# A change to a kernel

A Trainium2 kernel in Tile. Each change is traced through the code before it is run; then its result is given, and at the end why.

## The kernel

This version passes the check below. Lines that stand in the diff are not repeated here, as marked.

~~~python
from contextlib import ExitStack
import concourse.bass as bass
import concourse.tile as tile
from concourse import mybir
from concourse.bass import ts
from concourse.masks import make_identity
from concourse._compat import with_exitstack
F32 = mybir.dt.float32
AF = mybir.ActivationFunctionType
ALU = mybir.AluOpType
AX = mybir.AxisListType
PSUM = bass.MemoryType.PSUM
DRAM = bass.MemoryType.DRAM
P = 128
T = 512
NB = T // P
# ... lines 17 to 22 stand in the diff
def kernel_body(
    ctx: ExitStack,
    tc: tile.TileContext,
    x: bass.AP,
    w_in_t: bass.AP,
    w_conv: bass.AP,
    b_conv: bass.AP,
    w_dt_t: bass.AP,
    b_dt: bass.AP,
    w_bc_t: bass.AP,
    a_log: bass.AP,
    w_out_t: bass.AP,
    router_t: bass.AP,
    score_bias: bass.AP,
    gate_up_t: bass.AP,
    down_t: bass.AP,
    sh_gate_t: bass.AP,
    sh_up_t: bass.AP,
    sh_down_t: bass.AP,
    out: bass.AP,
):
    nc = tc.nc
    L, D = x.shape
    KD = D // P
    DI = w_dt_t.shape[0]
    M = DI // P
    NS = a_log.shape[1]
    TAPS = w_conv.shape[1]
    H = TAPS - 1
# ... lines 52 to 71 stand in the diff
        nc.vector.tensor_scalar_add(rstd, mv[:, :, 1], EPS)
        nc.scalar.activation(rstd, rstd, AF.Sqrt)
        nc.vector.reciprocal(rstd, rstd)
        for b, row in enumerate(rows):
# ... lines 76 to 81 stand in the diff
        p2 = c1.enter_context(tc.tile_pool(name="p2", bufs=2))
# ... lines 83 to 89 stand in the diff
            nc.sync.dma_start(t, x[ts(c, T), :].rearrange("(b p) d -> p b d", p=P))
            x_in[c] = t
        load_x(0)
        w_in = wp.tile([P, KD, 2 * DI], F32, tag="w_in", name="w_in")
        nc.sync.dma_start(w_in, w_in_t.rearrange("(k p) o -> p k o", p=P))
        wcv = wp.tile([P, M, TAPS], F32, tag="wcv", name="wcv")
        nc.sync.dma_start(wcv, w_conv.rearrange("(m p) k -> p m k", p=P))
        bcv = wp.tile([P, M], F32, tag="bcv", name="bcv")
        bdt = wp.tile([P, M], F32, tag="bdt", name="bdt")
        with nc.allow_non_contiguous_dma(reason="two small vectors"):
            nc.sync.dma_start(bcv, b_conv.rearrange("(m p) -> p m", p=P))
            nc.sync.dma_start(bdt, b_dt.rearrange("(m p) -> p m", p=P))
        w_bc = wp.tile([P, M, 2 * NS], F32, tag="w_bc", name="w_bc")
        nc.sync.dma_start(w_bc, w_bc_t.rearrange("(k p) o -> p k o", p=P))
        w_dt = wp.tile([P, M, DI], F32, tag="w_dt", name="w_dt")
        nc.sync.dma_start(w_dt, w_dt_t.rearrange("(k p) o -> p k o", p=P))
        aneg = wp.tile([P, M, NS], F32, tag="aneg", name="aneg")
        nc.sync.dma_start(aneg, a_log.rearrange("(m p) n -> p m n", p=P))
        w_out = wp.tile([P, M, D], F32, tag="w_out", name="w_out")
# ... lines 109 to 114 stand in the diff
        nc.vector.memset(hlast, 0.0)
        u_of, z_of, dt_of, bc_of, y_of = {}, {}, {}, {}, {}
        def front(c):
            xT = p1.tile([P, KD, T], F32, tag="xT", name=f"xT_{c}")
            u = p2.tile([P, M, T], F32, tag="u", name=f"u_{c}")
# ... lines 120 to 132 stand in the diff
                        )
                    nc.scalar.copy(xT[:, k, :], pt)
# ... lines 135 to 169 stand in the diff
                        start=(k == 0), stop=(k == M - 1),
                    )
                bc = p2.tile([2 * NS, T], F32, tag="bc", name=f"bc_{c}", bufs=1)
                nc.scalar.copy(bc, pb[: 2 * NS, :])
                bcd = dram.tile([2 * NS, T], F32, tag="bcd", name=f"bcd_{c}")
                nc.sync.dma_start(bcd, bc)
# ... lines 176 to 182 stand in the diff
                            start=(k == 0), stop=(k == M - 1),
                        )
                    nc.scalar.activation(
                        dt[:, m, :], pd, AF.Relu, bias=bdt[:, m : m + 1]
                    )
                    nc.scalar.activation(
                        e[:, m, :], pd, AF.Abs, bias=bdt[:, m : m + 1]
                    )
# ... lines 191 to 433 stand in the diff
    import concourse.tile as _tile
    from concourse import mybir as _mybir
    from concourse.bass_utils import run_bass_kernel_spmd as _run
    a = {k: np.asarray(v) for k, v in inputs.items()}
    x = a["L0_attn_x"]
    w_bc = np.stack([a["L0_attn_W_B"], a["L0_attn_W_C"]], axis=1)
    w_bc = w_bc.reshape(-1, w_bc.shape[-1])
    ins = {
        "x": x.reshape(-1, x.shape[-1]),
        "w_in_t": a["L0_attn_W_in"].T,
        "w_conv": a["L0_attn_W_conv"][:, 0, :],
        "b_conv": a["L0_attn_b_conv"],
        "w_dt_t": a["L0_attn_W_dt"].T,
        "b_dt": a["L0_attn_b_dt"],
        "w_bc_t": w_bc.T,
        "a_log": a["L0_attn_A_log"],
        "w_out_t": a["L0_attn_W_out"].T,
        "router_t": a["L0_ffn_router_weight"].T,
        "score_bias": a["L0_ffn_e_score_bias"],
        "gate_up_t": a["L0_ffn_gate_up_proj"].transpose(0, 2, 1),
        "down_t": a["L0_ffn_down_proj"].transpose(0, 2, 1),
        "sh_gate_t": a["L0_ffn_shared_gate_w"].T,
        "sh_up_t": a["L0_ffn_shared_up_w"].T,
        "sh_down_t": a["L0_ffn_shared_down_w"].T,
    }
    nc = _bacc.Bacc("TRN2", target_bir_lowering=False, num_devices=1)
    arrays, args = {}, []
    for name, v in ins.items():
        v = np.ascontiguousarray(v)
        arrays[f"in_{name}_dram"] = v
        args.append(
            nc.dram_tensor(
                f"in_{name}_dram", v.shape, _mybir.dt.from_np(v.dtype), kind="ExternalInput"
            ).ap()
        )
    shape = ins["x"].shape
    args.append(
        nc.dram_tensor(
            "out_0_dram", shape, _mybir.dt.from_np(np.dtype("float32")), kind="ExternalOutput"
        ).ap()
    )
    with _tile.TileContext(nc) as tc:
        kernel_body(tc, *args)
    r = _run(nc, [arrays], core_ids=[0])
    return r.results[0]["out_0_dram"].reshape(x.shape)
~~~

## The check

Each version is built for the chip and then run in the instruction-level simulator with its race detector on. The run must end, and the outputs must be finite and agree with the reference within bounds. A version can fail by a data race, a semaphore race, a deadlock, NaN or inf, wrong values, a read of memory that it has not written, or a refusal by the build. The simulator fills memory that was never written with NaN and refuses most reads of bytes that still belong to an earlier tile. Tile gives a tile its slot at its first write; tiles of one tag take their slots in the order in which the code first writes them, while other ready work may be reordered; a deadlock over slots is found when the kernel is built.

## Change 1, to the kernel above

~~~diff
--- before.py
+++ after.py
@@ -17,6 +17,8 @@
 EPS = 1e-5
 NORM_MIN = 1e-12
 TOP_K = 6
+BIG = 1610612736.0
+I32 = mybir.dt.int32
 PAD = -1.2345678e33
 GONE = -3.0e38
 @with_exitstack
@@ -52,20 +54,33 @@
     NC = L // T
     E = router_t.shape[1]
     IS = sh_gate_t.shape[1]
-    NG = 2
-    EG = 4
+    NSH = IS // P
+    ID = D
+    WT = D + 1
+    RW = WT + E
+    LANES = 2
+    SLOTS = L * TOP_K // P + E - 1
+    SLOTS += SLOTS % 2
+    DUMMY = float(SLOTS * P)
+    QC = -(-SLOTS // P)
+    full = [max(0, ((c + 1) * T * TOP_K // P - (E - 1)) // 2 * 2) for c in range(NC)]
+    full[NC - 1] = SLOTS
     const = ctx.enter_context(tc.tile_pool(name="const", bufs=1))
-    keep = ctx.enter_context(tc.tile_pool(name="keep", bufs=1))
-    stat = ctx.enter_context(tc.tile_pool(name="stat", bufs=2))
+    stat = ctx.enter_context(tc.tile_pool(name="stat", bufs=1))
+    q1 = ctx.enter_context(tc.tile_pool(name="q1", bufs=1))
+    q2 = ctx.enter_context(tc.tile_pool(name="q2", bufs=2))
     dram = ctx.enter_context(tc.tile_pool(name="dram", bufs=2, space=DRAM))
+    dr1 = ctx.enter_context(tc.tile_pool(name="dr1", bufs=1, space=DRAM))
+    ps_m = ctx.enter_context(tc.tile_pool(name="ps_m", bufs=2, space=PSUM))
+    def bank(name):
+        return ps_m.tile([P, T], F32, tag="mm", name=name)
     ident = const.tile([P, P], F32, tag="ident", name="ident")
     make_identity(nc, ident)
-    x1 = keep.tile([P, L // P, D], F32, tag="x1", name="x1")
     def layernorm(rows, name):
         n = len(rows)
         mv = stat.tile([P, n, 2], F32, tag="mv", name=f"mv_{name}")
         for b, row in enumerate(rows):
-            st = stat.tile([P, 6], F32, tag="bn", name=f"bn_{name}_{b}")
+            st = stat.tile([P, 6], F32, tag="bn", name=f"bn_{name}_{b}", bufs=2)
             nc.vector.bn_stats(st, row)
             nc.vector.bn_aggr(mv[:, b, :], st)
         rstd = stat.tile([P, n], F32, tag="rstd", name=f"rstd_{name}")
@@ -76,6 +91,382 @@
             nc.vector.tensor_scalar(
                 row, row, mv[:, b, 0:1], rstd[:, b : b + 1], ALU.subtract, ALU.mult
             )
+    def load_expert_constants():
+        nc.sync.dma_start(rw, router_t.rearrange("(k p) e -> p k e", p=P))
+        nc.sync.dma_start(sbias, score_bias.partition_broadcast(P))
+        nc.sync.dma_start(sg_w, sh_gate_t.rearrange("(k p) i -> p k i", p=P))
+        nc.sync.dma_start(su_w, sh_up_t.rearrange("(k p) i -> p k i", p=P))
+        nc.sync.dma_start(sd_w, sh_down_t.rearrange("(k p) d -> p k d", p=P))
+        nc.gpsimd.tensor_scalar_mul(sd_w, sd_w, 0.5)
+    rw = const.tile([P, KD, E], F32, tag="rw", name="rw")
+    sbias = const.tile([P, E], F32, tag="sbias", name="sbias")
+    sg_w = const.tile([P, KD, IS], F32, tag="sg_w", name="sg_w")
+    su_w = const.tile([P, KD, IS], F32, tag="su_w", name="su_w")
+    sd_w = const.tile([P, NSH, D], F32, tag="sd_w", name="sd_w")
+    ones = const.tile([P, P], F32, tag="ones", name="ones")
+    nc.vector.memset(ones, 1.0)
+    upto = const.tile([P, P], F32, tag="upto", name="upto")
+    nc.gpsimd.affine_select(
+        upto, ones, pattern=[[1, P]], compare_op=ALU.is_ge, fill=0.0,
+        base=0, channel_multiplier=-1,
+    )
+    rows_i = const.tile([P, L // P + 1], I32, tag="rows_i", name="rows_i")
+    nc.gpsimd.iota(rows_i, pattern=[[P, L // P + 1]], base=0, channel_multiplier=1)
+    place_i = const.tile([P, QC], I32, tag="place_i", name="place_i")
+    nc.gpsimd.iota(place_i, pattern=[[P * P, QC]], base=0, channel_multiplier=P)
+    place = const.tile([P, QC], F32, tag="place", name="place")
+    nc.vector.tensor_copy(place, place_i)
+    expert_i = const.tile([P, E], I32, tag="expert_i", name="expert_i")
+    nc.gpsimd.iota(expert_i, pattern=[[1, E]], base=0, channel_multiplier=0)
+    expert_no = const.tile([P, E], F32, tag="expert_no", name="expert_no")
+    nc.vector.tensor_copy(expert_no, expert_i)
+    blank = const.tile([P, RW], F32, tag="blank", name="blank")
+    nc.vector.memset(blank, 0.0)
+    nc.vector.tensor_copy(blank[:, ID : ID + 1].bitcast(I32), rows_i[:, L // P : L // P + 1])
+    run = const.tile([P, E], F32, tag="run", name="run")
+    given = const.tile([P, E], F32, tag="given", name="given")
+    done = const.tile([P, E], F32, tag="done", name="done")
+    opened = const.tile([P, E], F32, tag="opened", name="opened")
+    total = const.tile([P, 2], F32, tag="total", name="total")
+    lst = const.tile([P, 2, QC], F32, tag="lst", name="lst")
+    for t in (run, given, done, opened, total, lst):
+        nc.vector.memset(t, 0.0)
+    xs = dr1.tile([(SLOTS + 1) * P, RW], F32, tag="xs", name="xs")
+    acc = [dr1.tile([L + P, D], F32, tag=f"acc{i}", name=f"acc_{i}") for i in range(LANES)]
+    def blanked():
+        def rows(lo, hi):
+            def step():
+                nc.sync.dma_start(
+                    xs[lo * P : hi * P, :].rearrange("(j p) f -> p j f", p=P),
+                    blank.unsqueeze(1).to_broadcast([P, hi - lo, RW]),
+                )
+            return step
+        def sums(i):
+            def step():
+                lo = 0 if i else L // P
+                nc.sync.dma_start(
+                    acc[i][lo * P :, :].rearrange("(j p) f -> p j f", p=P),
+                    blank[:, :D].unsqueeze(1).to_broadcast([P, L // P + 1 - lo, D]),
+                )
+            return step
+        cuts = list(range(0, SLOTS, 28)) + [SLOTS + 1]
+        return [
+            *(rows(a, b) for a, b in zip(cuts[:-1], cuts[1:])),
+            *(sums(i) for i in range(LANES)),
+        ]
+    row_of, puts, adds = {}, [], []
+    def prepare(c):
+        row = row_of[c]
+        x1T = q1.tile([P, KD, T], F32, tag="x1T", name=f"x1T_{c}")
+        prob = stat.tile([P, NB, E], F32, tag="prob", name=f"prob_{c}")
+        mask = stat.tile([P, NB, E], F32, tag="mask", name=f"mask_{c}")
+        def transposed():
+            for k in range(KD):
+                pt = bank(f"pt_{c}_{k}")
+                for b in range(NB):
+                    nc.tensor.transpose(pt[:, ts(b, P)], row[:, b, ts(k, P)], ident)
+                nc.scalar.copy(x1T[:, k, :], pt)
+            nc.vector.tensor_copy(
+                row[:, :, ID : ID + 1].bitcast(I32),
+                rows_i[:, c * NB : (c + 1) * NB].unsqueeze(2),
+            )
+        def routed():
+            pr = bank(f"pr_{c}")
+            lg = pr[:, : NB * E].rearrange("p (b e) -> p b e", e=E)
+            for b in range(NB):
+                for k in range(KD):
+                    nc.tensor.matmul(
+                        lg[:, b, :], x1T[:, k, ts(b, P)], rw[:, k, :],
+                        start=(k == 0), stop=(k == KD - 1),
+                    )
+            mx = stat.tile([P, NB], F32, tag="mx", name=f"mx_{c}")
+            nc.vector.tensor_reduce(mx, lg, AX.X, ALU.max)
+            nc.vector.tensor_sub(
+                prob, lg, mx.unsqueeze(2).to_broadcast([P, NB, E])
+            )
+            nc.scalar.activation(prob, prob, AF.Exp)
+            sm = stat.tile([P, NB], F32, tag="sm", name=f"sm_{c}")
+            nc.vector.tensor_reduce(sm, prob, AX.X, ALU.add)
+            nc.vector.reciprocal(sm, sm)
+            nc.vector.tensor_mul(
+                prob, prob, sm.unsqueeze(2).to_broadcast([P, NB, E])
+            )
+        def picked():
+            score = stat.tile([P, NB, E + 2], F32, tag="score", name=f"score_{c}")
+            left = stat.tile([P, NB, E + 2], F32, tag="left", name=f"left_{c}")
+            top = stat.tile([P, NB, 8], F32, tag="top", name=f"top_{c}")
+            nc.vector.memset(score[:, :, E:], PAD)
+            nc.vector.tensor_add(
+                score[:, :, :E], prob, sbias.unsqueeze(1).to_broadcast([P, NB, E])
+            )
+            for b in range(NB):
+                nc.vector.max(top[:, b, :], score[:, b, :E])
+            nc.vector.memset(top[:, :, TOP_K:], PAD)
+            for b in range(NB):
+                nc.vector.match_replace(
+                    left[:, b, :], top[:, b, :], score[:, b, :], GONE
+                )
+            nc.vector.tensor_tensor(
+                mask, left[:, :, :E], score[:, :, :E], ALU.not_equal
+            )
+            nc.vector.tensor_mul(prob, mask, prob)
+            sm = stat.tile([P, NB], F32, tag="psm", name=f"psm_{c}")
+            nc.vector.tensor_reduce(sm, prob, AX.X, ALU.add)
+            nc.vector.tensor_scalar(sm, sm, NORM_MIN, 2.0, ALU.max, ALU.mult)
+            nc.vector.reciprocal(sm, sm)
+            nc.vector.tensor_mul(
+                row[:, :, WT:RW], prob, sm.unsqueeze(2).to_broadcast([P, NB, E])
+            )
+        at = stat.tile([P, NB, 8], I32, tag="at", name=f"at_{c}")
+        def sm_tile(what, shape=None):
+            return stat.tile(shape or [P, E], F32, tag=what, name=f"{what}_{c}")
+        def ranked():
+            before = sm_tile("before", [P, NB, E])
+            nc.vector.tensor_copy(before[:, 0, :], run)
+            for b in range(1, NB):
+                nc.vector.tensor_add(before[:, b, :], before[:, b - 1, :], mask[:, b - 1, :])
+            nc.vector.tensor_add(run, before[:, NB - 1, :], mask[:, NB - 1, :])
+            pk = bank(f"pk_{c}")
+            flat = pk[:, : NB * E]
+            nc.tensor.matmul(
+                flat, upto, mask.rearrange("p b e -> p (b e)"), start=True, stop=False
+            )
+            nc.tensor.matmul(
+                flat, ones, before.rearrange("p b e -> p (b e)"), start=False, stop=True
+            )
+            pc = bank(f"pc_{c}")
+            nc.tensor.matmul(pc[:, :E], ones, run, start=True, stop=True)
+            up, down = sm_tile("up"), sm_tile("down")
+            half = (P - 1) / 2.0
+            nc.vector.tensor_scalar(up, pc[:, :E], half, BIG, ALU.add, ALU.add)
+            nc.vector.tensor_scalar_add(up, up, -BIG)
+            if c < NC - 1:
+                nc.vector.tensor_scalar(down, pc[:, :E], -half, BIG, ALU.add, ALU.add)
+                nc.vector.tensor_scalar_add(down, down, -BIG)
+            else:
+                nc.vector.tensor_copy(down, up)
+            new, end, start = sm_tile("new"), sm_tile("end"), sm_tile("start")
+            nc.vector.tensor_sub(new, up, given)
+            nc.vector.tensor_tensor_scan(
+                end, ones[:, :E], new, total[:, 0:1], ALU.mult, ALU.add
+            )
+            nc.vector.tensor_sub(start, end, new)
+            off, delta = sm_tile("off"), sm_tile("delta")
+            nc.vector.tensor_sub(off, start, given)
+            nc.vector.scalar_tensor_tensor(
+                delta, opened, float(P), start, ALU.add, ALU.subtract
+            )
+            key = sm_tile("key", [P, NB, E])
+            pk3 = flat.rearrange("p (b e) -> p b e", e=E)
+            def wide(t):
+                return t.unsqueeze(1).to_broadcast([P, NB, E])
+            nc.vector.tensor_tensor(key, pk3, wide(given), ALU.is_le)
+            nc.vector.tensor_mul(key, key, wide(delta))
+            nc.vector.tensor_add(key, key, wide(off))
+            nc.vector.tensor_add(key, key, pk3)
+            nc.vector.tensor_mul(key, key, mask)
+            best = sm_tile("best", [P, NB, 8])
+            for b in range(NB):
+                nc.vector.max(best[:, b, :], key[:, b, :])
+            nc.vector.tensor_scalar_add(at, best, -1.0)
+            part, fin = sm_tile("part"), sm_tile("fin")
+            nc.vector.tensor_sub(part, given, done)
+            nc.vector.tensor_sub(fin, down, done)
+            fend, fstart = sm_tile("fend"), sm_tile("fstart")
+            nc.vector.tensor_tensor_scan(
+                fend, ones[:, :E], fin, total[:, 1:2], ALU.mult, ALU.add
+            )
+            nc.vector.tensor_sub(fstart, fend, fin)
+            base, first = sm_tile("base_e"), sm_tile("first")
+            nc.vector.tensor_sub(base, start, part)
+            nc.vector.scalar_tensor_tensor(
+                base, base, -DUMMY, fstart, ALU.add, ALU.subtract
+            )
+            nc.vector.scalar_tensor_tensor(first, part, 0.0, delta, ALU.is_gt, ALU.mult)
+            hot, one, val = (sm_tile(w, [P, QC, E]) for w in ("hot", "one", "val"))
+            for q in range(QC):
+                at_q = place[:, q : q + 1]
+                nc.vector.tensor_scalar(one[:, q, :], fend, at_q, None, ALU.is_le)
+                nc.vector.scalar_tensor_tensor(
+                    hot[:, q, :], fstart, at_q, one[:, q, :], ALU.is_le, ALU.subtract
+                )
+                nc.vector.scalar_tensor_tensor(
+                    one[:, q, :], fstart, at_q, hot[:, q, :], ALU.is_equal, ALU.mult
+                )
+                nc.vector.scalar_tensor_tensor(
+                    val[:, q, :], base, at_q, hot[:, q, :], ALU.add, ALU.mult
+                )
+            def wide_q(t):
+                return t.unsqueeze(1).to_broadcast([P, QC, E])
+            nc.vector.tensor_mul(one, one, wide_q(first))
+            nc.vector.tensor_add(val, val, one)
+            nc.vector.tensor_mul(hot, hot, wide_q(expert_no))
+            got = sm_tile("got", [P, 2, QC])
+            nc.vector.tensor_reduce(got[:, 0, :], val, AX.X, ALU.add)
+            nc.vector.tensor_reduce(got[:, 1, :], hot, AX.X, ALU.add)
+            nc.vector.tensor_add(lst, lst, got)
+            li = stat.tile([P, 2, QC], I32, tag="li", name=f"li_{c}")
+            nc.vector.tensor_scalar_add(li[:, 0, :], lst[:, 0, :], DUMMY)
+            nc.vector.tensor_copy(li[:, 1, :], lst[:, 1, :])
+            order = dram.tile([2, QC * P], I32, tag="order", name=f"order_{c}")
+            with nc.allow_non_contiguous_dma(reason="two short lists"):
+                nc.sync.dma_start(order.rearrange("v (q p) -> p v q", p=P), li)
+            order_of[c] = order
+            moved = sm_tile("moved")
+            nc.vector.scalar_tensor_tensor(
+                moved, end, -float(P), opened, ALU.add, ALU.subtract
+            )
+            nc.vector.scalar_tensor_tensor(moved, new, 0.0, moved, ALU.is_gt, ALU.mult)
+            nc.vector.tensor_add(opened, opened, moved)
+            nc.vector.tensor_copy(given, up)
+            nc.vector.tensor_copy(done, down)
+            nc.vector.tensor_copy(total[:, 0:1], end[:, E - 1 : E])
+            nc.vector.tensor_copy(total[:, 1:2], fend[:, E - 1 : E])
+        def put(b):
+            def step():
+                for k in range(TOP_K):
+                    i = nc.gpsimd.indirect_dma_start(
+                        out=xs,
+                        out_offset=bass.IndirectOffsetOnAxis(ap=at[:, b, k : k + 1], axis=0),
+                        in_=row[:, b, :],
+                        in_offset=None,
+                    )
+                    for j in puts:
+                        tc.declare_no_dep(i.ins, j, reason="rows of their own")
+                    puts.append(i.ins)
+            return step
+        hms = []
+        def shared(i):
+            def step():
+                pg = bank(f"spg_{c}_{i}")
+                for k in range(KD):
+                    nc.tensor.matmul(
+                        pg, sg_w[:, k, ts(i, P)], x1T[:, k, :],
+                        start=(k == 0), stop=(k == KD - 1),
+                    )
+                gt = q1.tile([P, T], F32, tag="sg", name=f"sg_{c}_{i}")
+                nc.scalar.activation(gt, pg, AF.Tanh, scale=0.5)
+                hm = q2.tile([P, T], F32, tag="shm", name=f"shm_{c}_{i}")
+                nc.vector.scalar_tensor_tensor(hm, gt, 1.0, pg, ALU.add, ALU.mult)
+                pu = bank(f"spu_{c}_{i}")
+                for k in range(KD):
+                    nc.tensor.matmul(
+                        pu, su_w[:, k, ts(i, P)], x1T[:, k, :],
+                        start=(k == 0), stop=(k == KD - 1),
+                    )
+                nc.vector.tensor_mul(hm, hm, pu)
+                hms.append(hm)
+            return step
+        def based():
+            base = q1.tile([P, NB, D], F32, tag="base", name=f"base_{c}")
+            for h in range(NB // 2):
+                po = bank(f"spo_{c}_{h}").rearrange("p (b d) -> p b d", d=D)
+                for b in range(2):
+                    for i in range(NSH):
+                        nc.tensor.matmul(
+                            po[:, b, :], hms[i][:, ts(2 * h + b, P)], sd_w[:, i, :],
+                            start=(i == 0), stop=(i == NSH - 1),
+                        )
+                nc.vector.tensor_add(
+                    base[:, 2 * h : 2 * h + 2, :], po, row[:, 2 * h : 2 * h + 2, :D]
+                )
+            i = nc.sync.dma_start(
+                acc[0][ts(c, T), :].rearrange("(b p) d -> p b d", p=P), base
+            )
+            for j in adds:
+                tc.declare_no_dep(i.ins, j, reason="rows of earlier chunks")
+        return [
+            transposed, routed, picked, ranked, *(put(b) for b in range(NB)),
+            *(shared(i) for i in range(NSH)), based,
+        ]
+    order_of, values = {}, {}
+    def loaded(c, j):
+        if (j - full[c - 1] if c else j) % 4 == 0:
+            n = min(4, full[c] - j)
+            v = [
+                nc.values_load_multi_w_load_instructions(
+                    order_of[c][w : w + 1, j : j + n],
+                    engines=[mybir.EngineType.SP], min_val=0, max_val=most,
+                    skip_runtime_bounds_check_because="the lists hold rows and experts",
+                )[1]
+                for w, most in enumerate((SLOTS * P, E - 1))
+            ]
+            for i in range(n):
+                values[j + i] = v[0][i], v[1][i]
+        xt = q2.tile([P, 2, D + 1], F32, tag="xt", name=f"xt_{j}")
+        wt = q2.tile([P, 2], F32, tag="wt", name=f"wt_{j}")
+        gu, dn = [], []
+        for i in range(2):
+            r, e = values[j + i]
+            rows = xs[bass.ds(r, P), :]
+            nc.sync.dma_start(xt[:, i, :], rows[:, : D + 1])
+            with nc.allow_non_contiguous_dma(reason="one weight a row"):
+                nc.sync.dma_start(wt[:, i : i + 1], xs[bass.ds(r, P), bass.ds(e + WT, 1)])
+            t = q2.tile([P, KD, 2 * P], F32, tag="gu", name=f"gu_{j + i}", bufs=4)
+            nc.sync.dma_start(
+                t, gate_up_t[bass.ds(e, 1), :, :].rearrange("o (k p) i -> p (o k) i", p=P)
+            )
+            gu.append(t)
+            t = q2.tile([P, D], F32, tag="dn", name=f"dn_{j + i}", bufs=4)
+            nc.sync.dma_start(t, down_t[bass.ds(e, 1), :, :].rearrange("o p d -> p (o d)"))
+            dn.append(t)
+        return xt, wt, gu, dn
+    def turned(j, xt):
+        pt = bank(f"pt_{j}")
+        pt4 = pt.rearrange("p (i k t) -> p i k t", i=2, k=KD)
+        for i in range(2):
+            for k in range(KD):
+                nc.tensor.transpose(pt4[:, i, k, :], xt[:, i, ts(k, P)], ident)
+        xT = q2.tile([P, 2, KD, P], F32, tag="xsT", name=f"xsT_{j}")
+        nc.scalar.copy(xT.rearrange("p i k t -> p (i k t)"), pt)
+        return xT
+    def middle(j, xT, gu):
+        pg = bank(f"pg_{j}").rearrange("p (h i t) -> p h i t", h=2, i=2)
+        for h in range(2):
+            for i in range(2):
+                for k in range(KD):
+                    nc.tensor.matmul(
+                        pg[:, h, i, :], gu[i][:, k, ts(h, P)], xT[:, i, k, :],
+                        start=(k == 0), stop=(k == KD - 1),
+                    )
+        gt = q2.tile([P, 2, P], F32, tag="gt", name=f"gt_{j}")
+        nc.scalar.activation(gt, pg[:, 0, :, :], AF.Tanh, scale=0.5)
+        hm = q2.tile([P, 2, P], F32, tag="hm", name=f"hm_{j}")
+        nc.vector.scalar_tensor_tensor(gt, gt, 1.0, pg[:, 0, :, :], ALU.add, ALU.mult)
+        nc.vector.tensor_mul(hm, gt, pg[:, 1, :, :])
+        return hm
+    def outer(j, hm, dn, wt, xt):
+        po = bank(f"po_{j}").rearrange("p (i d) -> p i d", i=2)
+        yt = q2.tile([P, 2, D], F32, tag="yt", name=f"yt_{j}")
+        for i in range(2):
+            nc.tensor.matmul(po[:, i, :], hm[:, i, :], dn[i], start=True, stop=True)
+        for i in range(2):
+            nc.scalar.mul(yt[:, i, :], po[:, i, :], wt[:, i : i + 1])
+            a = nc.gpsimd.indirect_dma_start(
+                out=acc[i % LANES],
+                out_offset=bass.IndirectOffsetOnAxis(
+                    ap=xt[:, i, ID : ID + 1].bitcast(I32), axis=0
+                ),
+                in_=yt[:, i, :],
+                in_offset=None,
+                compute_op=ALU.add,
+            )
+            adds.append(a.ins)
+    def tiles(c):
+        js = list(range(full[c - 1] if c else 0, full[c], 2))
+        st = {}
+        def stage(i):
+            def step():
+                if i < len(js):
+                    st[i] = loaded(c, js[i])
+                if 0 <= i - 1 < len(js):
+                    j, k = js[i - 1], i - 1
+                    xt, wt, gu, dn = st.pop(k)
+                    xT = turned(j, xt)
+                    hm = middle(j, xT, gu)
+                    outer(j, hm, dn, wt, xt)
+            return step
+        return [stage(i) for i in range(len(js) + 1)] if js else []
     with ExitStack() as c1:
         wp = c1.enter_context(tc.tile_pool(name="w1", bufs=1))
         p1 = c1.enter_context(tc.tile_pool(name="p1", bufs=1))
@@ -83,7 +474,6 @@
         p3 = c1.enter_context(tc.tile_pool(name="p3", bufs=3))
         ps_y = c1.enter_context(tc.tile_pool(name="ps_y", bufs=1, space=PSUM))
         ps_a = c1.enter_context(tc.tile_pool(name="ps_a", bufs=2, space=PSUM))
-        ps_m = c1.enter_context(tc.tile_pool(name="ps_m", bufs=2, space=PSUM))
         x_in = {}
         def load_x(c):
             t = p3.tile([P, NB, D], F32, tag="x", name=f"x_{c}")
@@ -109,6 +499,10 @@
         nc.sync.dma_start(w_out, w_out_t.rearrange("(k p) o -> p k o", p=P))
         nc.scalar.activation(aneg, aneg, AF.Exp)
         nc.vector.tensor_scalar_mul(aneg, aneg, -1.0)
+        taps = wp.tile([P, M, TAPS, P], F32, tag="taps", name="taps")
+        for m in range(M):
+            for k in range(TAPS):
+                nc.gpsimd.tensor_scalar_mul(taps[:, m, k, :], ident, wcv[:, m, k : k + 1])
         xin = wp.tile([P, M, H + T], F32, tag="xin", name="xin")
         nc.vector.memset(xin[:, :, T : T + H], 0.0)
         hlast = wp.tile([P, NS, M], F32, tag="hlast", name="hlast")
@@ -120,13 +514,12 @@
             z = p2.tile([P, M, T], F32, tag="z", name=f"z_{c}")
             dt = p2.tile([P, M, T], F32, tag="dt", name=f"dt_{c}")
             e = p1.tile([P, M, T], F32, tag="e", name=f"e_{c}")
-            ln = p1.tile([P, M, T], F32, tag="ln", name=f"ln_{c}")
             u_of[c], z_of[c], dt_of[c] = u, z, dt
             if c + 1 < NC:
                 load_x(c + 1)
             def transposed():
                 for k in range(KD):
-                    pt = ps_m.tile([P, T], F32, tag="mm", name=f"pxt_{c}_{k}")
+                    pt = bank(f"pxt_{c}_{k}")
                     for b in range(NB):
                         nc.tensor.transpose(
                             pt[:, ts(b, P)], x_in[c][:, b, ts(k, P)], ident
@@ -135,35 +528,35 @@
                 nc.gpsimd.tensor_copy(xin[:, :, 0:H], xin[:, :, T : T + H])
             def projected(m):
                 def step():
-                    px = ps_m.tile([P, T], F32, tag="mm", name=f"px_{c}_{m}")
+                    px = bank(f"px_{c}_{m}")
                     for k in range(KD):
                         nc.tensor.matmul(
                             px, w_in[:, k, ts(m, P)], xT[:, k, :],
                             start=(k == 0), stop=(k == KD - 1),
                         )
                     nc.scalar.copy(xin[:, m, H:], px)
-                    nc.scalar.activation(
-                        u[:, m, :], px, AF.Identity,
-                        bias=bcv[:, m : m + 1], scale=wcv[:, m, H : H + 1],
-                    )
-                    pz = ps_m.tile([P, T], F32, tag="mm", name=f"pz_{c}_{m}")
+                    pz = bank(f"pz_{c}_{m}")
                     for k in range(KD):
                         nc.tensor.matmul(
                             pz, w_in[:, k, ts(M + m, P)], xT[:, k, :],
                             start=(k == 0), stop=(k == KD - 1),
                         )
                     nc.scalar.copy(z[:, m, :], pz)
-                    for k in range(H):
-                        nc.vector.scalar_tensor_tensor(
-                            u[:, m, :], xin[:, m, k : k + T], wcv[:, m, k : k + 1],
-                            u[:, m, :], ALU.mult, ALU.add,
-                        )
+                    pv = bank(f"pv_{c}_{m}")
+                    for k in range(TAPS):
+                        nc.tensor.matmul(
+                            pv, taps[:, m, k, :], xin[:, m, k : k + T],
+                            start=(k == 0), stop=(k == TAPS - 1),
+                        )
+                    nc.scalar.activation(
+                        u[:, m, :], pv, AF.Identity, bias=bcv[:, m : m + 1]
+                    )
                 return step
             def gated():
                 nc.scalar.activation(u, u, AF.Silu)
                 nc.scalar.activation(z, z, AF.Silu)
             def b_and_c():
-                pb = ps_m.tile([P, T], F32, tag="mm", name=f"pb_{c}")
+                pb = bank(f"pb_{c}")
                 for k in range(M):
                     nc.tensor.matmul(
                         pb[: 2 * NS, :], w_bc[:, k, :], u[:, k, :],
@@ -176,7 +569,7 @@
                 bc_of[c] = bcd
             def stepped(m):
                 def step():
-                    pd = ps_m.tile([P, T], F32, tag="mm", name=f"pd_{c}_{m}")
+                    pd = bank(f"pd_{c}_{m}")
                     for k in range(M):
                         nc.tensor.matmul(
                             pd, w_dt[:, k, ts(m, P)], u[:, k, :],
@@ -191,243 +584,127 @@
                 return step
             def exponent():
                 nc.scalar.activation(e, e, AF.Exp, scale=-1.0)
+            def lost(m):
+                def step():
+                    w = p1.tile([P, T], F32, tag="w", name=f"w_{c}_{m}")
+                    nc.vector.tensor_scalar(
+                        w, e[:, m, :], 1.0, 1.0, ALU.add, ALU.subtract
+                    )
+                    nc.vector.tensor_sub(w, e[:, m, :], w)
+                    nc.vector.tensor_add(dt[:, m, :], dt[:, m, :], w)
+                return step
             def logarithm():
-                nc.scalar.activation(ln, e, AF.Ln, bias=1.0)
+                nc.scalar.activation(e, e, AF.Ln, bias=1.0)
             def softplus(m):
                 def step():
-                    w = p2.tile([P, T], F32, tag="w", name=f"w_{c}_{m}")
-                    nc.vector.tensor_scalar(
-                        w, e[:, m, :], 1.0, 1.0, ALU.add, ALU.subtract
-                    )
-                    nc.vector.tensor_sub(w, e[:, m, :], w)
-                    nc.vector.tensor_add(w, w, ln[:, m, :])
-                    nc.vector.tensor_add(dt[:, m, :], dt[:, m, :], w)
+                    nc.vector.tensor_add(dt[:, m, :], dt[:, m, :], e[:, m, :])
                     nc.vector.tensor_mul(u[:, m, :], u[:, m, :], dt[:, m, :])
                 return step
             return [
                 transposed, *(projected(m) for m in range(M)), gated, b_and_c,
-                *(stepped(m) for m in range(M)), exponent, logarithm,
+                *(stepped(m) for m in range(M)), exponent,
+                *(lost(m) for m in range(M)), logarithm,
                 *(softplus(m) for m in range(M)),
             ]
         def tail(c):
             z, y = z_of[c], y_of[c]
-            def projected(b):
+            row = q1.tile([P, NB, RW], F32, tag="row", name=f"row_{c}")
+            row_of[c] = row
+            def projected(h):
                 def step():
-                    row = x1[:, c * NB + b, :]
-                    po = ps_m.tile([P, T], F32, tag="mm", name=f"po_{c}_{b}")
-                    for k in range(M):
-                        nc.tensor.matmul(
-                            po[:, :D], z[:, k, ts(b, P)], w_out[:, k, :],
-                            start=(k == 0), stop=(k == M - 1),
-                        )
-                    nc.vector.tensor_add(row, po[:, :D], x_in[c][:, b, :])
+                    po = bank(f"px1_{c}_{h}").rearrange("p (b d) -> p b d", d=D)
+                    for b in range(2):
+                        for k in range(M):
+                            nc.tensor.matmul(
+                                po[:, b, :], z[:, k, ts(2 * h + b, P)], w_out[:, k, :],
+                                start=(k == 0), stop=(k == M - 1),
+                            )
+                    nc.vector.tensor_add(
+                        row[:, 2 * h : 2 * h + 2, :D], po, x_in[c][:, 2 * h : 2 * h + 2, :]
+                    )
                 return step
             def normalized():
-                layernorm([x1[:, c * NB + b, :] for b in range(NB)], f"a{c}")
+                layernorm([row[:, b, :D] for b in range(NB)], f"a{c}")
             for m in range(M):
                 nc.vector.tensor_mul(z[:, m, :], y[m], z[:, m, :])
-            return [*(projected(b) for b in range(NB)), normalized]
-        def scan(c, steps):
+            return [*(projected(h) for h in range(NB // 2)), normalized]
+        def scan(c, work):
             u, dt, bcd = u_of[c], dt_of[c], bc_of[c]
             y = [
                 ps_y.tile([P, T], F32, tag=f"y{m}", name=f"y_{c}_{m}") for m in range(M)
             ]
             y_of[c] = y
-            done = 0
+            work = sorted(work, key=lambda w: w[0])
+            done_ = 0
             for n in range(NS):
-                if n % NG == 0:
-                    bcb = p3.tile([P, 2 * NG, T], F32, tag="bcb", name=f"bcb_{c}_{n}")
-                    nc.sync.dma_start(
-                        bcb, bcd[2 * n : 2 * (n + NG), :].partition_broadcast(P)
-                    )
-                bn = bcb[:, 2 * (n % NG), :]
-                cn = bcb[:, 2 * (n % NG) + 1, :]
-                du = p2.tile([P, M, T], F32, tag="du", name=f"du_{c}_{n}")
-                nc.gpsimd.tensor_mul(
-                    du, u, bn.unsqueeze(1).to_broadcast([P, M, T])
-                )
-                for m in range(M):
-                    h = ps_a.tile([P, T], F32, tag="h", name=f"h_{c}_{n}_{m}")
-                    nc.scalar.activation(
-                        h, dt[:, m, :], AF.Exp, scale=aneg[:, m, n : n + 1]
-                    )
-                    nc.vector.tensor_tensor_scan(
-                        h, h, du[:, m, :], hlast[:, n, m : m + 1], ALU.mult, ALU.add
-                    )
-                    if c + 1 < NC:
-                        nc.scalar.copy(hlast[:, n, m : m + 1], h[:, T - 1 : T])
-                    hc = p2.tile([P, T], F32, tag="hc", name=f"hc_{c}_{n}_{m}", bufs=4)
-                    nc.vector.tensor_mul(hc, h, cn)
-                    nc.tensor.matmul(
-                        y[m], ident, hc, start=(n == 0), stop=(n == NS - 1)
-                    )
-                upto = len(steps) * (n + 1) // NS
-                for step in steps[done:upto]:
-                    step()
-                done = upto
+                bcb = p3.tile([P, 2, T], F32, tag="bcb", name=f"bcb_{c}_{n}")
+                nc.sync.dma_start(bcb, bcd[2 * n : 2 * n + 2, :].partition_broadcast(P))
+                bn, cn = bcb[:, 0, :], bcb[:, 1, :]
+                for g in range(M // 2):
+                    du = p2.tile([P, 2, T], F32, tag="du", name=f"du_{c}_{n}_{g}")
+                    nc.gpsimd.tensor_mul(
+                        du, u[:, 2 * g : 2 * g + 2, :],
+                        bn.unsqueeze(1).to_broadcast([P, 2, T]),
+                    )
+                    for i in range(2):
+                        m = 2 * g + i
+                        h = ps_a.tile([P, T], F32, tag="h", name=f"h_{c}_{n}_{m}")
+                        nc.scalar.activation(
+                            h, dt[:, m, :], AF.Exp, scale=aneg[:, m, n : n + 1]
+                        )
+                        nc.vector.tensor_tensor_scan(
+                            h, h, du[:, i, :], hlast[:, n, m : m + 1], ALU.mult, ALU.add
+                        )
+                        if c + 1 < NC:
+                            nc.scalar.copy(hlast[:, n, m : m + 1], h[:, T - 1 : T])
+                        hc = p3.tile([P, T], F32, tag="hc", name=f"hc_{c}_{n}_{m}")
+                        nc.vector.tensor_mul(hc, h, cn)
+                        nc.tensor.matmul(
+                            y[m], ident, hc, start=(n == 0), stop=(n == NS - 1)
+                        )
+                    now = (2 * n + g + 1) / (2.0 * NS)
+                    while done_ < len(work) and work[done_][0] < now:
+                        work[done_][1]()
+                        done_ += 1
+            for _, step in work[done_:]:
+                step()
+        def spread(steps, lo, hi):
+            return [(lo + (hi - lo) * i / len(steps), s) for i, s in enumerate(steps)]
         for step in front(0):
             step()
-        behind = []
+        load_expert_constants()
         for c in range(NC):
-            ahead = front(c + 1) if c + 1 < NC else []
-            scan(c, behind + ahead)
-            behind = tail(c)
-        for step in behind:
+            work = []
+            if c == 0:
+                work += spread(blanked(), 0.0, 0.9)
+            else:
+                work += spread(tail(c - 1), 0.0, 0.08)
+                work += spread(prepare(c - 1), 0.08, 0.4)
+                if full[c - 1]:
+                    work += spread(tiles(c - 1), 0.4, 1.0)
+            if c + 1 < NC:
+                work += spread(front(c + 1), 0.15, 0.95)
+            scan(c, work)
+        for step in tail(NC - 1):
             step()
-    wp = ctx.enter_context(tc.tile_pool(name="w2", bufs=1))
-    p2 = ctx.enter_context(tc.tile_pool(name="q2", bufs=2))
-    p3 = ctx.enter_context(tc.tile_pool(name="q3", bufs=3))
-    ps_o = ctx.enter_context(tc.tile_pool(name="ps_o", bufs=1, space=PSUM))
-    ps_g = ctx.enter_context(tc.tile_pool(name="ps_g", bufs=4, space=PSUM))
-    rw = wp.tile([P, KD, E], F32, tag="rw", name="rw")
-    nc.sync.dma_start(rw, router_t.rearrange("(k p) e -> p k e", p=P))
-    sbias = wp.tile([P, E], F32, tag="sbias", name="sbias")
-    nc.sync.dma_start(sbias, score_bias.partition_broadcast(P))
-    sg_w = wp.tile([P, KD, IS], F32, tag="sg_w", name="sg_w")
-    nc.sync.dma_start(sg_w, sh_gate_t.rearrange("(k p) i -> p k i", p=P))
-    su_w = wp.tile([P, KD, IS], F32, tag="su_w", name="su_w")
-    nc.sync.dma_start(su_w, sh_up_t.rearrange("(k p) i -> p k i", p=P))
-    sd_w = wp.tile([P, IS // P, D], F32, tag="sd_w", name="sd_w")
-    nc.sync.dma_start(sd_w, sh_down_t.rearrange("(k p) d -> p k d", p=P))
-    gu_w, dn_w = [], []
-    x1T_of, cmb_of = {}, {}
-    def prepare(c):
-        x1T = p2.tile([P, KD, T], F32, tag="x1T", name=f"x1T_{c}")
-        x1T_of[c] = x1T
-        prob = stat.tile([P, NB, E], F32, tag="prob", name=f"prob_{c}")
-        pick = stat.tile([P, NB, E], F32, tag="pick", name=f"pick_{c}")
-        def transposed():
-            for k in range(KD):
-                pt = ps_g.tile([P, T], F32, tag="g", name=f"pt_{c}_{k}")
-                for b in range(NB):
-                    nc.tensor.transpose(
-                        pt[:, ts(b, P)], x1[:, c * NB + b, ts(k, P)], ident
-                    )
-                nc.vector.tensor_copy(x1T[:, k, :], pt)
-        def routed():
-            pr = ps_g.tile([P, T], F32, tag="g", name=f"pr_{c}")
-            lg = pr[:, : NB * E].rearrange("p (b e) -> p b e", e=E)
-            for b in range(NB):
-                for k in range(KD):
-                    nc.tensor.matmul(
-                        lg[:, b, :], x1T[:, k, ts(b, P)], rw[:, k, :],
-                        start=(k == 0), stop=(k == KD - 1),
-                    )
-            mx = stat.tile([P, NB], F32, tag="mx", name=f"mx_{c}")
-            nc.vector.tensor_reduce(mx, lg, AX.X, ALU.max)
-            nc.vector.tensor_sub(
-                prob, lg, mx.unsqueeze(2).to_broadcast([P, NB, E])
-            )
-            nc.scalar.activation(prob, prob, AF.Exp)
-            sm = stat.tile([P, NB], F32, tag="sm", name=f"sm_{c}")
-            nc.vector.tensor_reduce(sm, prob, AX.X, ALU.add)
-            nc.vector.reciprocal(sm, sm)
-            nc.vector.tensor_mul(
-                prob, prob, sm.unsqueeze(2).to_broadcast([P, NB, E])
-            )
-        def picked():
-            score = stat.tile([P, NB, E + 2], F32, tag="score", name=f"score_{c}")
-            left = stat.tile([P, NB, E + 2], F32, tag="left", name=f"left_{c}")
-            top = stat.tile([P, NB, 8], F32, tag="top", name=f"top_{c}")
-            nc.gpsimd.memset(score[:, :, E:], PAD)
-            nc.vector.tensor_add(
-                score[:, :, :E], prob, sbias.unsqueeze(1).to_broadcast([P, NB, E])
-            )
-            for b in range(NB):
-                nc.vector.max(top[:, b, :], score[:, b, :E])
-            nc.vector.memset(top[:, :, TOP_K:], PAD)
-            for b in range(NB):
-                nc.vector.match_replace(
-                    left[:, b, :], top[:, b, :], score[:, b, :], GONE
-                )
-            nc.vector.tensor_tensor(
-                pick, left[:, :, :E], score[:, :, :E], ALU.not_equal
-            )
-            nc.vector.tensor_mul(pick, pick, prob)
-            sm = stat.tile([P, NB], F32, tag="sm", name=f"psm_{c}")
-            nc.vector.tensor_reduce(sm, pick, AX.X, ALU.add)
-            nc.vector.tensor_scalar_max(sm, sm, NORM_MIN)
-            nc.vector.reciprocal(sm, sm)
-            nc.vector.tensor_mul(
-                pick, pick, sm.unsqueeze(2).to_broadcast([P, NB, E])
-            )
-        def spread():
-            pc = ps_g.tile([P, T], F32, tag="g", name=f"pc_{c}")
-            for b in range(NB):
-                nc.tensor.transpose(pc[:E, ts(b, P)], pick[:, b, :], ident)
-            ct = p2.tile([E, T], F32, tag="ct", name=f"ct_{c}", bufs=1)
-            nc.vector.tensor_copy(ct, pc[:E, :])
-            cd = dram.tile([E, T], F32, tag="cd", name=f"cd_{c}")
-            nc.sync.dma_start(cd, ct)
-            cmb_of[c] = cd
-        return [transposed, routed, picked, spread]
-    steps = prepare(0)
-    for step in steps:
+        for step in prepare(NC - 1):
+            step()
+        rest = tiles(NC - 1)
+        for step in rest[:2]:
+            step()
+    for step in rest[2:]:
         step()
-    for e in range(E):
-        t = wp.tile([P, KD, 2 * P], F32, tag=f"gu{e}", name=f"gu_{e}")
-        nc.sync.dma_start(t, gate_up_t[e].rearrange("(k p) i -> p k i", p=P))
-        gu_w.append(t)
-        t = wp.tile([P, D], F32, tag=f"dn{e}", name=f"dn_{e}")
-        nc.sync.dma_start(t, down_t[e])
-        dn_w.append(t)
-    NSH = IS // P
-    acc_of, wide = {}, {}
-    def first(c, i):
-        x1T = x1T_of[c]
-        pg = ps_g.tile([P, T], F32, tag="g", name=f"pg_{c}_{i}")
-        pu = ps_g.tile([P, T], F32, tag="g", name=f"pu_{c}_{i}")
-        e = i - NSH
-        for k in range(KD):
-            w = sg_w[:, k, ts(i, P)] if e < 0 else gu_w[e][:, k, :P]
-            nc.tensor.matmul(pg, w, x1T[:, k, :], start=(k == 0), stop=(k == KD - 1))
-        for k in range(KD):
-            w = su_w[:, k, ts(i, P)] if e < 0 else gu_w[e][:, k, P:]
-            nc.tensor.matmul(pu, w, x1T[:, k, :], start=(k == 0), stop=(k == KD - 1))
-        g = p3.tile([P, T], F32, tag="g", name=f"g_{c}_{i}")
-        nc.scalar.activation(g, pg, AF.Silu)
-        hm = p3.tile([P, T], F32, tag="hm", name=f"hm_{c}_{i}")
-        if e >= 0:
-            if e % EG == 0:
-                cb = p3.tile([P, EG, T], F32, tag="cb", name=f"cb_{c}_{e}", bufs=2)
-                nc.sync.dma_start(cb, cmb_of[c][e : e + EG, :].partition_broadcast(P))
-                wide[0] = cb
-            nc.gpsimd.tensor_mul(g, g, wide[0][:, e % EG, :])
-        nc.vector.tensor_mul(hm, g, pu)
-        return hm
-    def second(c, i, hm):
-        w = sd_w[:, i, :] if i < NSH else dn_w[i - NSH]
-        if i == 0:
-            acc_of[c] = [
-                ps_o.tile([P, D], F32, tag=f"o{b}", name=f"o_{c}_{b}") for b in range(NB)
-            ]
-        for b in range(NB):
-            nc.tensor.matmul(
-                acc_of[c][b], hm[:, ts(b, P)], w,
-                start=(i == 0), stop=(i == NSH + E - 1),
-            )
-    def finish(c):
-        o = p2.tile([P, NB, D], F32, tag="out", name=f"out_{c}")
-        for b in range(NB):
-            nc.vector.tensor_add(o[:, b, :], acc_of[c][b], x1[:, c * NB + b, :])
-        layernorm([o[:, b, :] for b in range(NB)], f"f{c}")
-        nc.sync.dma_start(out[ts(c, T), :].rearrange("(b p) d -> p b d", p=P), o)
-    held = None
+    f2 = ctx.enter_context(tc.tile_pool(name="f2", bufs=3))
     for c in range(NC):
-        ahead = prepare(c + 1) if c + 1 < NC else []
-        for i in range(NSH + E):
-            hm = first(c, i)
-            if held is not None:
-                second(*held)
-                if held[1] == NSH + E - 1:
-                    finish(held[0])
-            held = (c, i, hm)
-            if i >= 8 and i % 4 == 0 and ahead:
-                ahead.pop(0)()
-        for step in ahead:
-            step()
-    second(*held)
-    finish(held[0])
+        o = []
+        for i in range(LANES):
+            t = f2.tile([P, NB, D], F32, tag=f"out{i}", name=f"out_{c}_{i}")
+            nc.sync.dma_start(t, acc[i][ts(c, T), :].rearrange("(b p) d -> p b d", p=P))
+            o.append(t)
+        for t in o[1:]:
+            nc.gpsimd.tensor_add(o[0], o[0], t)
+        layernorm([o[0][:, b, :] for b in range(NB)], f"f{c}")
+        nc.sync.dma_start(out[ts(c, T), :].rearrange("(b p) d -> p b d", p=P), o[0])
 def kernel(**inputs):
     import numpy as np
     import concourse.bacc as _bacc
~~~

### Trace

1. Inventory, in diff order.
   - Constants: `BIG`, `I32`, and `SLOTS`, `DUMMY`, `QC`, `full`.
   - Pools: `keep` goes; `stat` drops to one buffer; `q1`, `q2`, `dr1` and an outer `ps_m` (tag `mm`, 2 banks) come.
   - New routing: constants, DRAM tiles `xs` and `acc`, and `blanked`, `prepare`, `loaded`, `turned`, `middle`, `outer`, `tiles`.
   - Front: convolution by matmul with `taps`; `ln` folded into `e`; new `lost` steps.
   - Tail and scan: `row` replaces `x1`; projection in pairs; `du`, `bcb`, `hc` resized; work spread by fractions.
   - The dense expert phase goes; the end sums two `acc` lanes.

2. PSUM. `ps_y` has M tags with one buffer, and `ps_a` and `ps_m` have two each. The old second phase's `ps_o` and `ps_g` are gone, and `ps_m` only moves outward. With M = 4 that is 4+2+2 = 8 banks. A pair `px1` holds 2·D = 512 floats, so D = 256 and KD = 2. `pt4` is 2·2·128 = 512 floats, exactly one bank. The four groups of `pg` finish one after another, so no open group loses its bits to another's first matmul.

3. Convolution. Does the matmul reproduce the taps? `taps[:, m, k, :]` is `ident` times `wcv[:, m, k]`, a diagonal. The rhs is `xin[:, m, k : k + T]`; k = 0 starts in the history, and k = H reads the H..H+T just copied from `px`. The history copy stands in `transposed`, ahead of the overwrite. Bias is added by Identity. The values are the old ones.

4. Softplus. `lost` adds e-((1+e)-1) to `dt` while `e` is still exp. Only then does `logarithm` overwrite `e`, and `softplus` adds it. All lost steps precede logarithm in the returned list, so the in-place change closes.

5. Rounding to tiles. BIG = 1.5·2^30, where fp32 spacing is 128. Count 0 gives 63.5, rounded to 0; count 1 gives 64.5, to 128; count 128 gives 191.5, to 128. So `up` is the ceiling. For `down`, 127 gives 63.5, to 0, and 128 gives 64.5, to 128: the floor. VectorE computes in fp32 per the Trainium skill's VectorE page, so no wider intermediate spoils this.

6. Placement. `upto[p, j]` is one for j ≥ p, so the first matmul gives an inclusive rank; the second adds counts of earlier blocks and chunks. A rank above `given` gets start+(rank-given). A rank not above it gets opened+128-given+rank, inside the open tile. Example: given = 128, opened = 0, rank 100 gives key 100 and `at` 99. Six picked experts give six positive keys, and the unpicked ones are masked to zero, so columns 0 to 5 of `best` are the right ones.

7. The list. `part` is 0 or 128 and `fin` is a number of closed rows. For the first closed tile with part = 128, base+place gives start-128-DUMMY, and `first` adds opened+128-start, leaving opened-DUMMY. The next gives start-DUMMY. `li` adds DUMMY; empty places point at the blank tile. `place` is 128·(128q+p), matching `(q p)` in `order`.

8. Are `full[c]` places always closed? Closed tiles number at least total/128-(E-1), because each of E experts leaves at most 127 rows. `full` is that, rounded down to even. In the last chunk `down` is a copy of `up`, and the sum of ceilings is at most L·6/128+E-1, which `SLOTS` covers.

9. Unwritten bytes. `cuts` ends at SLOTS+1, so all of `xs`, the dummy tile included, is blanked before the puts. `row` gets `:D` from the tail, `ID` in `transposed`, and `WT:RW` in `picked`, all before `put`. `acc[1]` is blanked from row 0. `acc[0]` is blanked only from L, and `based` writes each chunk's rows before that chunk's tiles are emitted (0.4 is past the prepare range). A blank row carries index L+p, distinct within a tile, and weight 0. The skill's DMA page requires unique indices within one scatter; they are.

10. Declared independence. Puts skip each other: their rows differ by step 6. They still follow the blanking and precede the reads of `xs`, provided the dependency record keeps every put for a later reader; nothing printed shows otherwise. The base write skips earlier adds, which hit rows of earlier chunks or rows from L on. Could an add meet another add? Adds in one lane are not exempted, so the read-modify-write warning is met by the tracked dependency.

11. Slots. `z_{c+1}` is written from 0.15 on, past the tail's 0 to 0.08 reads of `z_{c-1}`. `x_{c+2}` is requested before the tail reads `x_{c-1}`, but those reads do not need the new load and can be scheduled ahead. `row` has one buffer: `based` of c-1 ends before `tail(c)` writes. Loads run one pair ahead with two `xt` and four `gu`, exactly two pairs. `hms` needs NSH buffers of a two-buffer tag, so NSH above 2 would cycle; IS is not printed.

12. Space with D = 256, M = 4, TAPS = 4. Inner pools: weights, taps and xin about 37 KiB, p1 14, p2 58, p3 30. q1 about 15, q2 about 32. Constants are about 9 to 15 and stat about 6. The sum is roughly 201 to 207 KiB against 208. IS, E, NS and L are not printed, so the exact byte sum cannot be formed.

13. Engines. GpSimd touches `sd_w`, `taps`, `du`, `upto`, the `xin` history, iotas and the final sum, all SBUF. Each VectorE instruction on a bank has only one PSUM tensor. The accumulating and indirect DMAs come from GpSimd, as required. The factor 2 in `sm` and the 0.5 on `sd_w` cancel the doubled tanh form of Silu.

14. Weighing. Indices, rounding and ordering close on the printed lines. The riskiest new access is the read `xs[bass.ds(r, P), :]` after mutually unordered puts, closed by the tracked dependency on `xs` and by distinct rows from `key`. Left over are SBUF margin and NSH, both resting on unprinted sizes. The forecast is that the version passes.

Verdict before the run: it passes the check (chance of passing: 73 in 100).

### Result

The version passed the check.

## Why change 1 passed

A near version read memory that it had not written, or went out of bounds:

~~~text
OOBError: RegAP byte_offset=4293931520 out of bounds for memref xs_113 with byte size max_offset=33292800
~~~

From that version to this one:

~~~diff
--- before.py
+++ after.py
@@ -18,5 +18,5 @@
 NORM_MIN = 1e-12
 TOP_K = 6
-BIG = 1073741824.0
+BIG = 1610612736.0
 I32 = mybir.dt.int32
 PAD = -1.2345678e33
~~~

The easiest place to break is the floor in `ranked`: `nc.vector.tensor_scalar(down, pc[:, :E], -half, BIG, ALU.add, ALU.add)`, then `-BIG`. `half` is 63.5, so any expert with fewer than 64 rows adds a negative number to `BIG`.

The deciding rule is fp32 spacing, with the VectorE page's fp32 compute. `1610612736.0` is 1.5·2^30, and spacing is 128 on both sides. Count 0 gives -63.5, which rounds to 0.

The near version's `1073741824.0` is 2^30, where spacing below is only 64. Counts 0 to 31 then give `down` = -64. `up` was unaffected, since it adds a positive number.

A negative `fin` puts `fend` below `fstart`, so the comparisons that build `hot` can yield -1 or let experts overlap, and `part` is no longer 0 or 128. `lst` then holds wrong rows for `xs[bass.ds(r, P), :]`.

The message fits. 33292800 bytes is 225·128 rows of 289 floats (with D = 256, E = 32, SLOTS = 224). 4293931520 is 2^32 - 1035776, and 1035776 / 1156 = 896: the load asked for row -896. The exact chain of sums to -896 was not traced. The `values_load_multi_w_load_instructions` call that reads the row from the list skips the runtime bounds check, so only correct rounding keeps the row in range.

On a chip. No chip run of this version is shown, and a pass in the simulator leaves that open.

The trace in hindsight. The forecast was right. Step 5 decided it: it gave spacing 128 at 1.5·2^30 and used it for both roundings. Its samples for `down`, 127 and 128, both have positive addends; a count below 64, where the addend is negative, was left untried, and counts 0 to 31 are the ones that separate the two constants. Steps 7 and 8 carry the floor on to the list soundly.



Steps 2, 11 and 12 rest on sizes not printed. The result settles that the SBUF total fits and that the build found no slot cycle, so NSH is at most 2, as `hms` with two `shm` buffers requires. Step 10's assumption that later readers still see every put is supported only as far as the simulator's race detector goes.

To carry over. When a kernel rounds by adding and subtracting a large constant, test the most negative addend as well as the positive ones: a constant exactly at a power of two has half the spacing just below it, and here the result becomes a DMA row address.
